# A change to a kernel

A Trainium2 kernel in raw Bass. Each change is traced through the code before it is run; then its result is given, and at the end why.

## The inputs

From the reference program:

~~~python
kernel_name = 'mk_macaron_d1_jaxref_r4_a1d12e'
_drawn_inputs = setup_inputs
def setup_inputs(seed: int=0):
    np.random.seed(seed)
    _w = jnp.asarray
    def _L0_attn_setup():
        import jax, jax.numpy as jnp
        import numpy as np
        D_MODEL = 512
        key = jax.random.key(seed)
        kx, kw, kb = jax.random.split(key, 3)
        B, T, D = (4, 1024, D_MODEL)
        x = jax.random.normal(kx, (B, T, D), dtype=jnp.float32)
        scale = 1.0 / np.sqrt(D)
        W = jax.random.uniform(kw, (D, 3 * D), dtype=jnp.float32, minval=-scale, maxval=scale)
        b = jax.random.uniform(kb, (3 * D,), dtype=jnp.float32, minval=-scale, maxval=scale)
        return {'x': x, 'W': W, 'b': b}
    _L0_attn_in = _L0_attn_setup()
    def _L0_ffn_setup():
        import jax, jax.numpy as jnp
        import numpy as np
        EPS = 1e-06
        Q_B = 128.0
        def layer_norm(x):
            mean = jnp.mean(x, axis=-1, keepdims=True)
            var = jnp.var(x, axis=-1, keepdims=True)
            return (x - mean) / jnp.sqrt(var + EPS)
        def absmax_quant(x):
            gamma = jnp.max(jnp.abs(x), axis=-1, keepdims=True)
            x_hat = jnp.clip(x * Q_B / gamma, -Q_B + EPS, Q_B - EPS)
            return x_hat * gamma / Q_B
        def ternarize_weights(w):
            gamma = jnp.mean(jnp.abs(w))
            return jnp.sign(jnp.round(w / (gamma + EPS))) * gamma
        def bitlinear(x, w):
            xn = layer_norm(x)
            x_hat = xn + jax.lax.stop_gradient(absmax_quant(xn) - xn)
            w_hat = w + jax.lax.stop_gradient(ternarize_weights(w) - w)
            return jnp.einsum('bsd,od->bso', x_hat, w_hat)
        key = jax.random.key(seed)
        k1, k2, k3 = jax.random.split(key, 3)
        B, S, D = (4, 512, 512)
        x = jax.random.normal(k1, (B, S, D), dtype=jnp.float32)
        w_fc = jax.random.normal(k2, (4 * D, D), dtype=jnp.float32) / np.sqrt(D)
        w_proj = jax.random.normal(k3, (D, 4 * D), dtype=jnp.float32) / np.sqrt(4 * D)
        return {'x': x, 'w_fc': w_fc, 'w_proj': w_proj}
    _L0_ffn_in = _L0_ffn_setup()
    _d = {'L0_attn_x': _L0_attn_in['x'], 'L0_attn_W': _L0_attn_in['W'], 'L0_attn_b': _L0_attn_in['b'], 'L0_ffn_w_fc': _L0_ffn_in['w_fc'], 'L0_ffn_w_proj': _L0_ffn_in['w_proj']}
    _x0 = _d['L0_attn_x']
    _d['L0_attn_x'] = jax.random.normal(jax.random.fold_in(jax.random.key(seed), 1), (2, 2048, 512), dtype=_x0.dtype)
    del _x0
    return _d
def setup_inputs(seed=0):
    import zlib
    import numpy as np
    out = dict(_drawn_inputs(seed))
    spreads = {}
    factors = {'L0_attn_b': 8.0}
    for name, (base, spread) in spreads.items():
        noise = np.random.default_rng([zlib.crc32(name.encode()), seed]).standard_normal(out[name].shape)
        drawn = base * np.exp(spread * noise) if base else spread * noise
        out[name] = jnp.asarray(drawn.astype(out[name].dtype))
    for name, factor in factors.items():
        out[name] = (out[name] * factor).astype(out[name].dtype)
    return out
~~~

## The kernel

This version passes the check below. Parts that the changes do not touch are left out, as marked.

~~~python
from contextlib import ExitStack
import concourse.bass as bass
from concourse import mybir
F32 = mybir.dt.float32
F16 = mybir.dt.float16
ALU = mybir.AluOpType
ACT = mybir.ActivationFunctionType
AX = mybir.AxisListType
P = 128
EPS_LN = 1e-5
EPS_BIT = 1e-6
XS = 2048.0
US = 1024.0
GS = 2.0 ** -5
TS = GS * US
def wait(eng, sem, value):
    if isinstance(value, int) and value <= 0:
        return
    eng.wait_ge(sem, value)
def macaron_kernel(nc, x, WT, W, b, wfT, wpT, out):
    NB, T, D = x.shape
    F = wfT.shape[1]
    DC = D // P
    FB = F // P
    SUB = 4
    TOK = SUB * P
    NT = NB * T // TOK
    TPB = T // TOK
    LAG = 4
    STEPS = FB
    NS = NT * SUB
# ... lines 32 to 38 left out
    with ExitStack() as ctx:
        def sb(name, shape, dt=F32):
            return ctx.enter_context(nc.sbuf_tensor(name, shape, dt))
        def sem(name):
            return ctx.enter_context(nc.semaphore(name))
        X = sb("X", [P, NS, D])
# ... lines 45 to 47 left out
        qT = sb("qT", [P, 2, 2, DC, P], F16)
        G2 = sb("G2", [P, LAG, 2, TOK], F16)
        U = sb("U", [P, 2, 2, DC, D], F16)
# ... lines 51 to 57 left out
        ones32 = sb("ones32", [P, P])
# ... lines 59 to 62 left out
        def region(a, n, dt=F32):
            r = scratch[:, a:a + n]
            return r.bitcast(dt) if dt != F32 else r
        hl = region(0, 2048, F16).rearrange("p (h s d) -> p h s d", h=2, s=SUB)
        hlA = region(2048, 2048, F16).rearrange("p (h s d) -> p h s d", h=2, s=SUB)
        hlQ = region(4096, 2048, F16).rearrange("p (h s d) -> p h s d", h=2, s=SUB)
# ... lines 69 to 75 left out
        GH = region(6144, 2048, F16).rearrange("p (h c d) -> p h c d", h=2, c=DC)
# ... lines 77 to 81 left out
        def small(name, *shape):
            return sb(name, [P, *shape])
# ... lines 84 to 90 left out
        negm, negmk, nmc, m2, var, varc, veP, pwP, rzP, zP, cP = (
            small(n, SUB) for n in ("negm", "negmk", "nmc", "m2", "var", "varc", "veP", "pwP", "rzP", "zP", "cP"))
        half = small("half", SUB)
        absum = small("absum", 2, 4)
        gam = small("gam", 2)
        theta = small("theta", 2, 2)
        hscale, kap, cs, kinv = (small(n, 1) for n in ("hscale", "kap", "cs", "kinv"))
# ... lines 98 to 105 left out
        def bank(name):
            return ctx.enter_context(nc.psum_tensor(name, [P, 512], F32))
        H = [bank("H0"), bank("H1")]
        A = [bank(f"A{s}") for s in range(SUB)]
        S = [bank("S0"), bank("S1")]
        QB = S + H
# ... lines 112 to 123 left out
        tsum_ready, tsum_saved = sem("tsum_ready"), sem("tsum_saved")
        ub_chain, ub_diag, ub_row, ub_prod, ub_hi, ub_lo = (
            sem(n) for n in ("u_chain", "u_diag", "u_row", "u_prod", "u_hi", "u_lo"))
        ln_stat, ln_aggr, ln_pre, ln_pow, ln_r, ln_v, ln_hi, ln_lo = (
            {k: sem(f"{n}{k}") for k in "FAQ"} for n in
            ("ln_stat", "ln_aggr", "ln_pre", "ln_pow", "ln_r", "ln_v", "ln_hi", "ln_lo"))
        ln_mean = {k: sem(f"ln_mean{k}") for k in "FA"}
        t_ready, t_saved = sem("t_ready"), sem("t_saved")
        h_ready, gelu_done, sq_done, hi_done, lo_done, acc_done, acc_one, proj_done = (
            sem(n) for n in ("h_ready", "gelu_done", "sq_done", "hi_done", "lo_done", "acc_done",
                             "acc_one", "proj_done"))
        stat_ready, post_step, post_pre, post_pow, p_sub, x_pre, x_sub = (
            sem(n) for n in ("stat_ready", "post_step", "post_pre", "post_pow", "p_sub", "x_pre", "x_sub"))
        gram_ready, gram_saved = sem("gram_ready"), sem("gram_saved")
        mu_saved = sem("mu_saved")
        qt_ready, qt_saved, q_ready, q_mul, q_add, q_saved = (
            sem(n) for n in ("qt_ready", "qt_saved", "q_ready", "q_mul", "q_add", "q_saved"))
# ... lines 141 to 146 left out
        POST = 9
        RC = 15
# ... lines 149 to 200 left out
            def rsqrt(dst, src, pre, done, k, per=1):
                pool.wait_ge(pre, per * (k + 1))
                nc.gpsimd.tensor_tensor(dst[:], src[:], half[:], ALU.pow).then_inc(done, 1)
            def tile(n, gram, nxt):
                if gram:
                    rsqrt(pwA, veA, ln_pre["A"], ln_pow["A"], n - 1)
                if nxt:
                    rsqrt(pw, ve, ln_pre["F"], ln_pow["F"], n + 1)
                rsqrt(pwP, veP, post_pre, post_pow, n)
# ... lines 210 to 225 left out
        def _(pe):
            def transposes(i, k, src, sm_lo, dst_bank, done, chunk=0):
                ps = dst_bank[:].bitcast(F16).rearrange("p (h c t) -> p h c t", h=2, c=DC)
                pe.wait_ge(sm_lo, SUB * k + i + 1)
                for h in range(2):
                    for c in range(DC):
                        last = nc.tensor.transpose(ps[:, h, c, :], src[:, h, i, c * P:(c + 1) * P], id16[:])
                last.then_inc(done, 1)
            def fc(n, b):
                B = FB * n + b
                wait(pe, gelu_done, B - 1)
                for c in range(DC):
                    for h in range(2):
                        last = nc.tensor.matmul(H[b % 2][:], wf[:, c, b * P:(b + 1) * P], xT[:, h, c, :],
                                                start=(c == 0 and h == 0), stop=(c == DC - 1 and h == 1))
                last.then_inc(h_ready, 1)
            def proj(n, b):
                pe.wait_ge(lo_done, FB * n + b + 1)
                if b == 0:
                    wait(pe, x_sub, SUB * n)
                for s in range(SUB):
                    for h in range(2):
                        last = nc.tensor.matmul(A[s][:], G2[:, b % LAG, h, s * P:(s + 1) * P], wp[:, b, :],
                                                start=(b == 0 and h == 0), stop=(b == FB - 1 and h == 1))
                    if b == FB - 1:
                        last.then_inc(p_sub, 1)
                if b < FB - 1:
                    last.then_inc(proj_done, 1)
            def gram(n, m):
                if m == 0:
                    pe.wait_ge(ln_lo["A"], SUB * n)
                if m < 2 and n_has_q[0]:
                    pe.wait_ge(q_mul, SUB * (n - (NT - 1)) + 3 + m)
                if m >= 2:
                    pe.wait_ge(gram_saved, DC * (n - 1) + m - 1)
                w = D - m * P
                g = S[m % 2]
                for s in range(SUB):
                    for i, (l, r) in enumerate(((0, 0), (0, 1), (1, 0))):
                        last = nc.tensor.matmul(g[:, 0:w], hlA[:, l, s, m * P:(m + 1) * P],
                                                hlA[:, r, s, m * P:D],
                                                start=(s == 0 and i == 0), stop=(s == SUB - 1 and i == 2))
                if m == DC - 1:
                    for c in range(DC):
                        for s in range(SUB):
                            for h in range(2):
                                last = nc.tensor.matmul(g[:, 256 + c:257 + c], hlA[:, h, s, c * P:(c + 1) * P],
                                                        ones16[:, 0:1], start=(s == 0 and h == 0),
                                                        stop=(s == SUB - 1 and h == 1))
                last.then_inc(gram_ready, 1)
            def q_transpose(n, s):
                m = n - (NT - 1)
                if s >= 2:
                    pe.wait_ge(q_mul, SUB * m + s - 1)
                transposes(s, m, hlQ, ln_lo["Q"], S[s % 2], qt_ready)
            def q_product(n, s):
                m = n - (NT - 1)
                pe.wait_ge(qt_saved, SUB * m + s + 1)
                for c in range(DC):
                    for i, (l, r) in enumerate(((0, 0), (0, 1), (1, 0))):
                        last = nc.tensor.matmul(S[s % 2][:], qT[:, s % 2, l, c, :], U[:, 0, r, c, :],
                                                start=(c == 0 and i == 0), stop=(c == DC - 1 and i == 2))
                last.then_inc(q_ready, 1)
            n_has_q = [False]
            def tile(n, with_gram, with_q, nxt, hooks=None):
                n_has_q[0] = with_q
                for b in range(LAG):
                    if b == 0:
                        pe.wait_ge(t_saved, SUB * (n + 1))
                    if hooks:
                        hooks(b)
                    fc(n, b)
                    if with_q and b == 0:
                        q_transpose(n, 0)
                        q_transpose(n, 1)
                    if with_q and b >= 2:
                        q_product(n, b - 2)
                for b in range(LAG, STEPS):
                    if hooks:
                        hooks(b)
                    fc(n, b)
                    if hooks and (b - LAG) % 4 == 0:
                        pe.wait_ge(tern_p, (b - LAG) // 4 + 1)
                    proj(n, b - LAG)
                    if with_q:
                        if b in (5, 6):
                            q_transpose(n, b - 3)
                        if b in (7, 8):
                            q_product(n, b - 5)
                    if with_gram and 10 <= b < 14:
                        gram(n, b - 10)
                for i in range(SUB):
                    if nxt:
                        if i < 2:
                            if with_gram:
                                pe.wait_ge(gram_saved, DC * (n - 1) + 3 + i)
                            elif with_q:
                                pe.wait_ge(q_mul, SUB * (n - (NT - 1)) + 3 + i)
                            elif hooks:
                                pe.wait_ge(tsum_saved, 1)
                        elif i == 2:
                            pe.wait_ge(t_saved, SUB * (n + 1) + 1)
                        else:
                            pe.wait_ge(post_step, POST * n + 4)
                        transposes(i, n + 1, hl, ln_lo["F"], S[i % 2], t_ready)
                    if i == 2:
                        stats(n, nxt)
                    if hooks and i == 0:
                        pe.wait_ge(tern_p, 4)
                    proj(n, FB - LAG + i)
            def stats(n, nxt):
                pe.wait_ge(acc_done, FB * (n + 1))
                if nxt:
                    pe.wait_ge(t_saved, SUB * (n + 1) + 2)
                for j, a in enumerate((acc1, acc2)):
                    for s in range(SUB):
                        last = nc.tensor.matmul(S[1][:, SUB * j + s:SUB * j + s + 1], a[:, s * P:(s + 1) * P],
                                                ones32[:, 0:1], start=True, stop=True)
                last.then_inc(stat_ready, 1)
            def quad(o, n):
                pe.wait_ge(g_lo, DC * (o + 1))
                pe.wait_ge(t_saved, SUB * (n + 2))
                for h in range(2):
                    ps = S[h][:].bitcast(F16)
                    k = 0
                    for i in range(DC - 1):
                        for j in range(i + 1, DC):
                            last = nc.tensor.transpose(ps[:, k * P:(k + 1) * P], GH[:, h, i, j * P:(j + 1) * P],
                                                       id16[:])
                            k += 1
                    last.then_inc(gt_ready, 1)
                for g in range(DC):
                    m = DC - 1 - g
                    if g == 1:
                        pe.wait_ge(gt_saved, 2 * (o + 1))
                    for j, r in ((1, 0), (0, 1)):
                        r += 2 if g % 2 == 0 else 0
                        if g >= 2:
                            pe.wait_ge(gu_saved, 2 * (DC * o + g - 2) + r % 2 + 1)
                        for c in reversed(range(DC)) if g else range(DC):
                            first_c = DC - 1 if g else 0
                            last_c = DC - 1 - first_c
                            for i, (l, h) in enumerate(((0, 0), (0, 1), (1, 0))):
                                last = nc.tensor.matmul(QB[r][:], GH[:, l, c, m * P:(m + 1) * P], U[:, j, h, c, :],
                                                        start=(c == first_c and i == 0),
                                                        stop=(c == last_c and i == 2))
                        last.then_inc(gu_ready, 1)
                pe.wait_ge(qd, 6 * DC * (o + 1))
                for r in range(6):
                    a = (sums[:, r, :] if r < 4 else more[:, r - 4, :])
                    for c in range(DC):
                        last = nc.tensor.matmul(S[0][:, DC * r + c:DC * r + c + 1], a[:, c * P:(c + 1) * P],
                                                ones32[:, 0:1], start=True, stop=True)
                last.then_inc(red_ready, 1)
                if n >= NT - 2:
                    pe.wait_ge(red_saved, o + 1)
            def rows(o, n):
                pe.wait_ge(t_saved, SUB * (n + 2))
                for j in range(2):
                    pe.wait_ge(s_diag, 2 * o + j + 1)
                    for c in range(DC):
                        last = nc.tensor.matmul(S[j][:, c * P:(c + 1) * P], ones32[:], diag[:, j, c, :],
                                                start=True, stop=True)
                    last.then_inc(s_row, 1)
                pe.wait_ge(s_saved, 2 * (o + 1))
            pe.wait_ge(const_ready, 7)
            for i in range(SUB):
                if i >= 2:
                    pe.wait_ge(t_saved, i - 1)
                transposes(i, 0, hl, ln_lo["F"], S[i % 2], t_ready)
            pe.wait_ge(abs_dve, 2)
            pe.wait_ge(abs_act, 2)
            nc.tensor.matmul(H[0][:, 0:4], ones32[:], absum[:, 0, :], start=True, stop=True
                             ).then_inc(total_ready, 1)
            def first(b):
                if b % 4 == 0:
                    pe.wait_ge(tern_f, b // 4 + 1)
                if b == 4:
                    pe.wait_ge(abs_dve, 4)
                    pe.wait_ge(abs_act, 4)
                    nc.tensor.matmul(A[0][:, 0:4], ones32[:], absum[:, 1, :], start=True, stop=True
                                     ).then_inc(total_ready, 1)
                    pe.wait_ge(scal, 8)
                if b in (8, 9):
                    j = b - 8
                    pe.wait_ge(ub_diag, j + 1)
                    for c in range(DC):
                        last = nc.tensor.matmul(S[j][:, c * P:(c + 1) * P], ones32[:], diag[:, j, c, :],
                                                start=True, stop=True)
                    last.then_inc(ub_row, 1)
                if b == 12:
                    pe.wait_ge(ub_prod, 8)
                    pe.wait_ge(tern_p, 4)
                    for c in range(FB):
                        last = nc.tensor.matmul(S[1][:], ones16[:], wp[:, c, :], start=(c == 0),
                                                stop=(c == FB - 1))
                    last.then_inc(tsum_ready, 1)
# ... lines 423 to 439 left out
        def _(act):
            def ln_wait(kind, k, half, before=None):
                if half:
                    act.wait_ge(ln_lo[kind], SUB * k + 2)
                else:
                    if kind == "F":
# ... lines 446 to 448 left out
                    if before:
                        act.wait_ge(*before)
            def ln_rows(kind, k, t, dst, half):
                buf = ub if kind == "Q" else vb
                for s in (2 * half, 2 * half + 1):
# ... lines 454 to 458 left out
                                         ).then_inc(ln_v[kind], 1)
                for s in (2 * half, 2 * half + 1):
                    act.wait_ge(ln_v[kind], SUB * k + s + 1)
                    nc.scalar.activation(dst[:, 0, s, :], buf[:, s % 2, :], ACT.Copy).then_inc(ln_hi[kind], 1)
            def save_transposed(i, k, dst, ready, done):
                act.wait_ge(ready, SUB * k + i + 1)
                nc.scalar.activation(dst, S[i % 2][:].bitcast(F16).rearrange("p (h c t) -> p h c t", h=2, c=DC),
                                     ACT.Copy).then_inc(done, 1)
            def gelu(n, b):
                B = FB * n + b
                act.wait_ge(h_ready, B + 1)
                wait(act, acc_done, B - 1)
                nc.scalar.activation(gf[:, b % 2, :], H[b % 2][:], ACT.Gelu, scale=hscale[:, 0:1]
                                     ).then_inc(gelu_done, 1)
            def split(n, b, rows):
                B = FB * n + b
                act.wait_ge(gelu_done, B + 1)
                if b >= LAG:
                    act.wait_ge(proj_done, (FB - 1) * n + b - LAG + 1)
                else:
                    wait(act, p_sub, SUB * n)
                nc.scalar.activation(G2[:, b % LAG, 0, :], gf[:, b % 2, :], ACT.Copy, scale=kap[:, 0:1]
                                     ).then_inc(hi_done, 1)
                wait(act, acc_done, B - 1)
                if rows:
                    kind, k, t, dst, half, before = rows
                    ln_wait(kind, k, half, before)
                nc.scalar.activation(sq[:, b % 2, :], gf[:, b % 2, :], ACT.Square).then_inc(sq_done, 1)
            def tile(n, with_gram, with_q, nxt, hooks=None, next_q=True):
                m = n - (NT - 1)
                t = n + 1 - NT if with_q else n + 1
                f = 12 if with_q else 11
                for b in range(STEPS + 1):
                    if b < STEPS:
                        gelu(n, b)
                    rows = []
                    if with_q and next_q and b in (11, 13):
                        rows = ["Q", m + 1, m + 1, hlQ, (b - 11) // 2, (q_saved, SUB * (m + 1))]
                    if with_gram and b in (4, 6):
                        rows = ["A", n - 1, n - 1, hlA, (b - 4) // 2, (ln_lo["F"], SUB * (n + 1))]
                    if nxt and b in (f, f + 2):
                        rows = ["F", n + 1, t, hl, (b - f) // 2,
                                (ln_lo["A"], SUB * n) if with_gram else (ln_lo["F"], SUB * (n + 1))]
                    if b:
                        split(n, b - 1, rows)
                    if rows:
                        ln_rows(*rows[:-1])
                    if hooks:
                        hooks(b)
                    if with_q:
                        for s in {1: (0, 1), 6: (2,), 7: (3,)}.get(b, ()):
                            act.wait_ge(qt_ready, SUB * m + s + 1)
                            if s >= 2:
                                act.wait_ge(q_ready, SUB * m + s - 1)
                            nc.scalar.activation(qT[:, s % 2], S[s % 2][:].bitcast(F16).rearrange(
                                "p (h c t) -> p h c t", h=2, c=DC), ACT.Copy).then_inc(qt_saved, 1)
                if nxt:
                    for i in range(SUB):
                        if i == 0:
                            act.wait_ge(h_ready, FB * (n + 1))
                        save_transposed(i, n + 1, xT[:, :, :, i * P:(i + 1) * P], t_ready, t_saved)
            act.wait_ge(s_x[0], 16)
# ... lines 521 to 526 left out
            for c in (1, 3):
                act.wait_ge(s_wf[c], 16)
                nc.scalar.activation(dump[:, 1024 * (c - 1):1024 * (c + 1)], wf_st[:, c, :], ACT.Abs,
                                     accum_out=absum[:, 0, c:c + 1]).then_inc(abs_act, 1)
            act.wait_ge(abs_act, 2)
            for c in (1, 3):
                act.wait_ge(s_wp[c], 16)
                nc.scalar.activation(dump[:, 1024 * (c - 1):1024 * (c + 1)].rearrange("p (c d) -> p c d", d=D),
                                     wp_st[c // 2][:, 4 * (c % 2):4 * (c % 2) + 4, :], ACT.Abs,
                                     accum_out=absum[:, 1, c:c + 1]).then_inc(abs_act, 1)
            act.wait_ge(abs_act, 4)
            act.wait_ge(scal, 5)
            def first(b):
                if 9 <= b < 13:
                    for i in (2 * (b - 9), 2 * (b - 9) + 1):
                        act.wait_ge(ub_prod, i + 1)
                        nc.scalar.activation(U[:, i // 4, 0, i % 4, :], ub[:, i % 2, :], ACT.Copy
                                             ).then_inc(ub_hi, 1)
# ... lines 545 to 550 left out
            def quad(o):
                act.wait_ge(gt_ready, 2 * o + 1)
                k = 0
                for i in range(DC - 1):
                    w = DC - 1 - i
                    last = nc.scalar.activation(
                        GH[:, 0, i + 1:DC, i * P:(i + 1) * P],
                        S[0][:].bitcast(F16)[:, k * P:(k + w) * P].rearrange("p (c d) -> p c d", c=w), ACT.Copy)
                    k += w
                last.then_inc(gt_saved, 1)
# ... lines 561 to 576 left out
        def _(dve):
            V = nc.vector
            def ln_stats(kind, k, s, row):
                V.bn_stats((st if kind == "F" else stA)[:, s, :], X[:, row, :]).then_inc(ln_stat[kind], 1)
            def ln_var(kind, k, t):
                stats = st if kind == "F" else stA
                A0 = 5 * k
                dve.wait_ge(ln_stat[kind], SUB * (k + 1))
                V.tensor_tensor(msum[:], stats[:, :, 1], stats[:, :, 4], ALU.add).then_inc(ln_aggr[kind], 1)
                V.tensor_tensor(mdif[:], stats[:, :, 1], stats[:, :, 4], ALU.subtract).then_inc(ln_aggr[kind], 1)
                V.tensor_tensor(vsum[:], stats[:, :, 2], stats[:, :, 5], ALU.add).then_inc(ln_aggr[kind], 1)
                dve.wait_ge(ln_aggr[kind], A0 + 2)
                V.scalar_tensor_tensor(vdif[:], mdif[:], D / 4.0, mdif[:], ALU.mult, ALU.mult
                                       ).then_inc(ln_aggr[kind], 1)
                mean = mF[:] if kind == "F" else mA[:]
                V.tensor_scalar(mean, msum[:], 0.5, None, ALU.mult).then_inc(ln_mean[kind], 1)
                dve.wait_ge(ln_aggr[kind], A0 + 4)
                V.tensor_tensor(vtot[:], vsum[:], vdif[:], ALU.add).then_inc(ln_aggr[kind], 1)
                dve.wait_ge(ln_aggr[kind], A0 + 5)
                if kind == "A":
                    V.tensor_scalar(veA[:], vtot[:], 1.0 / D, EPS_LN, ALU.mult, ALU.add).then_inc(ln_pre["A"], 1)
                else:
                    V.tensor_scalar(ve[:], vtot[:], (1.0 + EPS_BIT) / D, EPS_LN * EPS_BIT, ALU.mult, ALU.add
                                    ).then_inc(ln_pre["F"], 1)
                    V.reciprocal(rz[:], vtot[:]).then_inc(ln_r["F"], 1)
            def ln_scale(kind, k, t):
                if kind == "A":
                    dve.wait_ge(ln_pow["A"], k + 1)
                    V.tensor_scalar(rA[:, bass.ts(t, SUB)], pwA[:], XS, None, ALU.mult).then_inc(ln_r["A"], 1)
                    dve.wait_ge(ln_r["A"], 2 * k + 1)
                    dve.wait_ge(ln_mean["A"], k + 1)
                    V.scalar_tensor_tensor(nbA[:, bass.ts(t, SUB)], mA[:], -1.0, rA[:, bass.ts(t, SUB)],
                                           ALU.mult, ALU.mult).then_inc(ln_r["A"], 1)
                else:
                    dve.wait_ge(ln_r["F"], 4 * k + 1)
                    V.tensor_tensor(zz[:], rz[:], vtot[:], ALU.mult).then_inc(ln_r["F"], 1)
                    dve.wait_ge(ln_r["F"], 4 * k + 2)
                    dve.wait_ge(ln_pow["F"], k + 1)
                    V.scalar_tensor_tensor(rf[:], pw[:], XS, zz[:], ALU.mult, ALU.mult).then_inc(ln_r["F"], 1)
                    dve.wait_ge(ln_r["F"], 4 * k + 3)
                    dve.wait_ge(ln_mean["F"], k + 1)
                    V.scalar_tensor_tensor(nbF[:], mF[:], -1.0, rf[:], ALU.mult, ALU.mult).then_inc(ln_r["F"], 1)
            def ln_low(kind, k, s, dst):
                buf = ub if kind == "Q" else vb
                dve.wait_ge(ln_hi[kind], SUB * k + s + 1)
                dve.wait_ge(ln_v[kind], SUB * k + s + 1)
                V.tensor_tensor(dst[:, 1, s, :], buf[:, s % 2, :], dst[:, 0, s, :], ALU.subtract
                                ).then_inc(ln_lo[kind], 1)
            def ln_lows(kind, k, half, dst):
                ln_low(kind, k, 2 * half, dst)
                ln_low(kind, k, 2 * half + 1, dst)
            def hidden(n, b):
                B = FB * n + b
                dve.wait_ge(hi_done, B + 1)
                V.scalar_tensor_tensor(G2[:, b % LAG, 1, :], gf[:, b % 2, :], kap[:, 0:1], G2[:, b % LAG, 0, :],
                                       ALU.mult, ALU.subtract).then_inc(lo_done, 1)
                if b == 0:
                    V.tensor_copy(acc1[:], gf[:, 0, :]).then_inc(acc_one, 1)
                else:
                    dve.wait_ge(acc_one, B)
                    V.tensor_tensor(acc1[:], acc1[:], gf[:, b % 2, :], ALU.add).then_inc(acc_one, 1)
                dve.wait_ge(sq_done, B + 1)
                if b == 0:
                    V.tensor_copy(acc2[:], sq[:, 0, :]).then_inc(acc_done, 1)
                else:
                    dve.wait_ge(acc_done, B)
                    V.tensor_tensor(acc2[:], acc2[:], sq[:, b % 2, :], ALU.add).then_inc(acc_done, 1)
            def post_scalars(n):
                P0 = POST * n
                dve.wait_ge(stat_ready, n + 1)
                V.tensor_scalar(negm[:], S[1][:, 0:SUB], -1.0 / F, None, ALU.mult).then_inc(post_step, 1)
                V.tensor_scalar(negmk[:], S[1][:, 0:SUB], -1.0 / F, kap[:, 0:1], ALU.mult, ALU.mult
                                ).then_inc(post_step, 1)
                dve.wait_ge(post_step, P0 + 1)
                V.tensor_tensor(m2[:], negm[:], negm[:], ALU.mult).then_inc(post_step, 1)
                dve.wait_ge(post_step, P0 + 3)
                V.scalar_tensor_tensor(var[:], S[1][:, SUB:2 * SUB], 1.0 / F, m2[:], ALU.mult, ALU.subtract
                                       ).then_inc(post_step, 1)
                dve.wait_ge(post_step, P0 + 4)
                V.tensor_scalar(veP[:], var[:], 0.0, EPS_BIT, ALU.max, ALU.add).then_inc(post_pre, 1)
                V.tensor_scalar(varc[:], var[:], 0.0, None, ALU.max).then_inc(post_step, 1)
                dve.wait_ge(post_step, P0 + 5)
                V.reciprocal(rzP[:], varc[:]).then_inc(post_step, 1)
                dve.wait_ge(post_step, P0 + 6)
                V.tensor_tensor(zP[:], rzP[:], varc[:], ALU.mult).then_inc(post_step, 1)
            def post_rows(n, t):
                dve.wait_ge(post_step, POST * n + 7)
                dve.wait_ge(post_pow, n + 1)
                V.scalar_tensor_tensor(cP[:], pwP[:], cs[:, 0:1], zP[:], ALU.mult, ALU.mult
                                       ).then_inc(post_step, 1)
                dve.wait_ge(post_step, POST * n + 8)
                V.tensor_tensor(nmc[:], negmk[:], cP[:], ALU.mult).then_inc(post_step, 1)
                dve.wait_ge(post_step, POST * (n + 1))
                for s in range(SUB):
                    row = SUB * t + s
                    V.scalar_tensor_tensor(X[:, row, :], Tsum[:], nmc[:, s:s + 1], X[:, row, :],
                                           ALU.mult, ALU.add).then_inc(x_pre, 1)
                for s in range(SUB):
                    row = SUB * t + s
                    dve.wait_ge(x_pre, SUB * n + s + 1)
                    dve.wait_ge(p_sub, SUB * n + s + 1)
                    V.scalar_tensor_tensor(X[:, row, :], A[s][:], cP[:, s:s + 1], X[:, row, :],
                                           ALU.mult, ALU.add).then_inc(x_sub, 1)
            def gram_add(n, m):
# ... lines 681 to 685 left out
                V.scalar_tensor_tensor(Gacc[:, m, m * P:D], S[m % 2][:, 0:w], GS / XS / XS, Gacc[:, m, m * P:D],
                                       ALU.mult, ALU.add).then_inc(gram_saved, 1)
            def q_add_rows(n, s):
                m = n - (NT - 1)
                row = SUB * m + s
                k = SUB * m + s
                dve.wait_ge(q_ready, k + 1)
                if s >= 2:
                    dve.wait_ge(q_saved, k - 1)
                V.tensor_tensor(ub[:, s % 2, :], S[s % 2][:], Srow[:], ALU.mult).then_inc(q_mul, 1)
                V.tensor_tensor(X[:, row, :], X[:, row, :], Brow[:], ALU.add).then_inc(q_add, 1)
                dve.wait_ge(q_mul, k + 1)
                dve.wait_ge(q_add, k + 1)
                V.tensor_tensor(X[:, row, :], X[:, row, :], ub[:, s % 2, :], ALU.add).then_inc(q_saved, 1)
            def tile(n, with_gram, with_q, nxt, hooks=None, next_q=True):
                m = n - (NT - 1)
                t = n + 1 - NT if with_q else n + 1
                f = 12 if with_q else 11
                if hooks is None:
                    post_rows(n - 1, n - 1 if with_gram else n - 1 - NT)
                for b in range(STEPS):
                    if with_gram and b == 0:
                        dve.wait_ge(x_sub, SUB * n)
                    if with_q and b in (5, 9):
                        dve.wait_ge(q_saved, SUB * m + (2 if b == 5 else 4))
                    hidden(n, b)
                    if hooks:
                        hooks(b)
                    if with_q:
                        if next_q and b in (11, 13):
                            ln_lows("Q", m + 1, (b - 11) // 2, hlQ)
                        if b in (2, 3, 7, 8):
                            q_add_rows(n, (2, 3, 7, 8).index(b))
                    if with_gram:
                        if b < 2:
                            for s in (2 * b, 2 * b + 1):
                                ln_stats("A", n - 1, s, SUB * (n - 1) + s)
                        if b == 1:
                            ln_var("A", n - 1, n - 1)
                        if b == 2:
                            ln_scale("A", n - 1, n - 1)
                        if b in (4, 6):
                            ln_lows("A", n - 1, (b - 4) // 2, hlA)
                        if 10 <= b < 14:
                            gram_add(n, b - 10)
                    if nxt:
                        s01, s23 = (5, 9) if with_q else (7, 8)
                        if b in (s01, s23):
                            for s in ((0, 1) if b == s01 else (2, 3)):
                                ln_stats("F", n + 1, s, SUB * t + s)
                        if b == s23:
                            ln_var("F", n + 1, t)
                        if b == f - 2:
                            ln_scale("F", n + 1, t)
                        if b in (f, f + 2):
                            ln_lows("F", n + 1, (b - f) // 2, hl)
                post_scalars(n)
            V.memset(Gacc[:], 0.0).then_inc(g_zero, 1)
            V.memset(mu[:], 0.0).then_inc(g_zero, 1)
            dve.wait_ge(s_x[0], 16)
            for s in range(SUB):
                ln_stats("F", 0, s, s)
# ... lines 748 to 751 left out
            for c in (0, 2):
                dve.wait_ge(s_wf[c], 16)
                V.tensor_reduce(absum[:, 0, c:c + 1], wf_st[:, c, :], AX.X, ALU.add, apply_absolute_value=True
                                ).then_inc(abs_dve, 1)
            def thresholds(j, total):
                dve.wait_ge(total_ready, j + 1)
                V.tensor_reduce(gam[:, j:j + 1], total, AX.X, ALU.add).then_inc(scal, 1)
                dve.wait_ge(scal, 1 if j == 0 else 7)
                V.tensor_scalar(gam[:, j:j + 1], gam[:, j:j + 1], 1.0 / (D * F), None, ALU.mult).then_inc(scal, 1)
                dve.wait_ge(scal, 2 if j == 0 else 8)
                V.tensor_scalar(theta[:, j, 0:1], gam[:, j:j + 1], EPS_BIT, 0.5, ALU.add, ALU.mult
                                ).then_inc(neg_ready, 1)
                V.tensor_scalar(theta[:, j, 1:2], gam[:, j:j + 1], EPS_BIT, -0.5, ALU.add, ALU.mult
                                ).then_inc(neg_ready, 1)
                dve.wait_ge(neg_ready, 2 * (j + 1))
            def ternary(j, i, src, dst, below, done):
                V.tensor_scalar(below, src, theta[:, j, 1:2], None, ALU.is_lt).then_inc(done[0], 1)
                dve.wait_ge(done[0], i + 1)
                V.scalar_tensor_tensor(dst, src, theta[:, j, 0:1], below, ALU.is_gt, ALU.subtract
                                       ).then_inc(done[1], 1)
            below_done = neg_ready
            thresholds(0, H[0][:, 0:4])
            dve.wait_ge(scal, 2)
            V.tensor_scalar(hscale[:], gam[:, 0:1], 1.0 / XS, None, ALU.mult).then_inc(scal, 1)
            V.tensor_scalar(kinv[:], gam[:, 0:1], 1.0 / 64, None, ALU.mult).then_inc(scal, 1)
            dve.wait_ge(scal, 4)
            V.reciprocal(kap[:], kinv[:]).then_inc(scal, 1)
            below = wp[:].rearrange("p c d -> p (c d)")[:, 0:2048].rearrange("p (c d) -> p c d", c=DC)
            for i in range(4):
# ... lines 781 to 785 left out
                V.scalar_tensor_tensor(wf[:, :, cols], wf_st[:, :, cols], theta[:, 0, 0:1], below,
                                       ALU.is_gt, ALU.subtract).then_inc(tern_f, 1)
            for c in (0, 2):
                dve.wait_ge(s_wp[c], 16)
                V.tensor_reduce(absum[:, 1, c:c + 1], wp_st[c // 2][:, 4 * (c % 2):4 * (c % 2) + 4, :], AX.XY,
                                ALU.add, apply_absolute_value=True).then_inc(abs_dve, 1)
            dve.wait_ge(scal, 5)
            V.tensor_scalar(cs[:], gam[:, 0:1], 0.5 / 64, None, ALU.mult).then_inc(scal, 1)
            def first(b):
                if b == 0:
                    dve.wait_ge(total_ready, 2)
                    V.tensor_reduce(gam[:, 1:2], A[0][:, 0:4], AX.X, ALU.add).then_inc(scal, 1)
                    dve.wait_ge(scal, 7)
                    V.tensor_scalar(gam[:, 1:2], gam[:, 1:2], 1.0 / (D * F), None, ALU.mult).then_inc(scal, 1)
                    dve.wait_ge(scal, 8)
                    V.tensor_scalar(theta[:, 1, 0:1], gam[:, 1:2], EPS_BIT, 0.5, ALU.add, ALU.mult
                                    ).then_inc(thr_p, 1)
                    V.tensor_scalar(theta[:, 1, 1:2], gam[:, 1:2], EPS_BIT, -0.5, ALU.add, ALU.mult
                                    ).then_inc(thr_p, 1)
                    dve.wait_ge(scal, 6)
                    V.tensor_tensor(cs[:], cs[:], gam[:, 1:2], ALU.mult).then_inc(thr_p, 1)
                    dve.wait_ge(thr_p, 3)
                if b < 4:
                    i = b
                    src = wp_st[i // 2][:, 4 * (i % 2):4 * (i % 2) + 4, :]
                    lowv = low16[:]
                    wait(dve, tern_p, i)
                    V.tensor_scalar(lowv, src, theta[:, 1, 1:2], None, ALU.is_lt).then_inc(thr_p, 1)
                    dve.wait_ge(thr_p, 3 + i + 1)
                    V.scalar_tensor_tensor(wp[:, 4 * i:4 * i + 4, :], src, theta[:, 1, 0:1], lowv,
                                           ALU.is_gt, ALU.subtract).then_inc(tern_p, 1)
                if b == 4:
                    dve.wait_ge(s_WT, 16)
                    dve.wait_ge(s_b, 16)
                    V.tensor_reduce(acol[:], WT_st, AX.X, ALU.max, apply_absolute_value=True
                                    ).then_inc(ub_chain, 1)
                    V.tensor_reduce(babs[:], bcol[:, 0:8].rearrange("p (c a) -> p c a", a=1), AX.X, ALU.max,
                                    apply_absolute_value=True).then_inc(ub_chain, 1)
                    dve.wait_ge(ub_chain, 2)
                    V.tensor_tensor(acol[:], acol[:], babs[:], ALU.max).then_inc(ub_chain, 1)
                    dve.wait_ge(ub_chain, 3)
                    V.reciprocal(ra[:], acol[:]).then_inc(ub_chain, 1)
                    dve.wait_ge(ub_chain, 4)
                    V.tensor_scalar(raS[:], ra[:], US, None, ALU.mult).then_inc(ub_chain, 1)
                    V.tensor_tensor(bn[:], bcol[:, 0:8], ra[:], ALU.mult).then_inc(ub_chain, 1)
                    dve.wait_ge(ub_chain, 6)
                if b == 5:
                    for j in range(2):
                        for c in range(DC):
                            last = V.tensor_scalar(diag[:, j, c, :], id32[:], raS[:, 4 * j + c:4 * j + c + 1], None,
                                                   ALU.mult)
                        last.then_inc(ub_diag, 1)
                if 7 <= b < 11:
                    if b == 7:
                        dve.wait_ge(s_W, 16)
                    for i in (2 * (b - 7), 2 * (b - 7) + 1):
                        j, c = i // 4, i % 4
                        dve.wait_ge(ub_row, j + 1)
                        if i >= 2:
                            dve.wait_ge(ub_lo, i - 1)
                        V.tensor_tensor(ub[:, i % 2, :], S[j][:], W_st[:, c, j, :], ALU.mult
                                        ).then_inc(ub_prod, 1)
            def first_all(b):
                first_low(b)
                first(b)
                if b == 12:
                    dve.wait_ge(tsum_ready, 1)
                    V.tensor_copy(Tsum[:], S[1][:]).then_inc(tsum_saved, 1)
# ... lines 854 to 924 left out
                def chain(ins):
                    c0[0] += 1
                    ins.then_inc(red_chain, 1)
                    dve.wait_ge(red_chain, c0[0])
                def chain_v(ins):
                    c1[0] += 1
                    ins.then_inc(sc_chain, 1)
                    dve.wait_ge(sc_chain, c1[0])
# ... lines 933 to 966 left out
            def quad_rows(o):
                for j, row in ((0, Srow), (1, Brow)):
                    dve.wait_ge(s_row, 2 * o + j + 1)
                    V.tensor_copy(row[:], S[j][:]).then_inc(s_saved, 1)
                dve.wait_ge(s_saved, 2 * (o + 1))
# ... lines 972 to 990 left out
def kernel(L0_attn_x, L0_attn_W, L0_attn_b, L0_ffn_w_fc, L0_ffn_w_proj):
# ... lines 992 to 1003 left out
    args = [nc.dram_tensor(n, a.shape, F32, kind="ExternalInput").ap() for n, a in arrays.items()]
    out = nc.dram_tensor("out", arrays["x"].shape, F32, kind="ExternalOutput").ap()
# ... lines 1006 to 1008 left out
~~~

## The check

Each version is built for the chip and then run in the instruction-level simulator with its race detector on. The run must end, and the outputs must be finite and agree with the reference within bounds. A version can fail by a data race, a semaphore race, a deadlock, NaN or inf, wrong values, a read of memory that it has not written, or a refusal by the build. The simulator fills memory that was never written with NaN and refuses most reads of bytes that still belong to an earlier tile.

## Change 1, to the kernel above

~~~diff
--- before.py
+++ after.py
@@ -289,17 +289,18 @@
             n_has_q = [False]
             def tile(n, with_gram, with_q, nxt, hooks=None):
                 n_has_q[0] = with_q
+                if with_q:
+                    pe.wait_ge(post_step, POST * (n - 1) + 4)
+                    q_transpose(n, 0)
+                    q_transpose(n, 1)
                 for b in range(LAG):
                     if b == 0:
                         pe.wait_ge(t_saved, SUB * (n + 1))
                     if hooks:
                         hooks(b)
                     fc(n, b)
-                    if with_q and b == 0:
-                        q_transpose(n, 0)
-                        q_transpose(n, 1)
-                    if with_q and b >= 2:
-                        q_product(n, b - 2)
+                    if with_q and b in (1, 2):
+                        q_product(n, b - 1)
                 for b in range(LAG, STEPS):
                     if hooks:
                         hooks(b)
@@ -315,36 +316,36 @@
                     if with_gram and 10 <= b < 14:
                         gram(n, b - 10)
                 for i in range(SUB):
-                    if nxt:
-                        if i < 2:
-                            if with_gram:
-                                pe.wait_ge(gram_saved, DC * (n - 1) + 3 + i)
-                            elif with_q:
-                                pe.wait_ge(q_mul, SUB * (n - (NT - 1)) + 3 + i)
-                            elif hooks:
-                                pe.wait_ge(tsum_saved, 1)
-                        elif i == 2:
-                            pe.wait_ge(t_saved, SUB * (n + 1) + 1)
-                        else:
-                            pe.wait_ge(post_step, POST * n + 4)
-                        transposes(i, n + 1, hl, ln_lo["F"], S[i % 2], t_ready)
-                    if i == 2:
-                        stats(n, nxt)
                     if hooks and i == 0:
                         pe.wait_ge(tern_p, 4)
+                    if i == 3:
+                        stats(n, nxt)
                     proj(n, FB - LAG + i)
+                    if nxt and i < 2:
+                        if i == 0:
+                            if with_gram:
+                                pe.wait_ge(gram_saved, DC * n)
+                            if with_q:
+                                pe.wait_ge(q_mul, SUB * (n - (NT - 2)))
+                            if hooks:
+                                pe.wait_ge(tsum_saved, 1)
+                        else:
+                            pe.wait_ge(gelu_done, FB * (n + 1))
+                        for j in (2 * i, 2 * i + 1):
+                            transposes(j, n + 1, hl, ln_lo["F"], QB[j], t_ready)
             def stats(n, nxt):
                 pe.wait_ge(acc_done, FB * (n + 1))
                 if nxt:
-                    pe.wait_ge(t_saved, SUB * (n + 1) + 2)
+                    pe.wait_ge(t_saved, SUB * (n + 1) + 1)
                 for j, a in enumerate((acc1, acc2)):
                     for s in range(SUB):
-                        last = nc.tensor.matmul(S[1][:, SUB * j + s:SUB * j + s + 1], a[:, s * P:(s + 1) * P],
+                        last = nc.tensor.matmul(S[0][:, SUB * j + s:SUB * j + s + 1], a[:, s * P:(s + 1) * P],
                                                 ones32[:, 0:1], start=True, stop=True)
                 last.then_inc(stat_ready, 1)
             def quad(o, n):
                 pe.wait_ge(g_lo, DC * (o + 1))
                 pe.wait_ge(t_saved, SUB * (n + 2))
+                pe.wait_ge(post_step, POST * n + 4)
                 for h in range(2):
                     ps = S[h][:].bitcast(F16)
                     k = 0
@@ -381,6 +382,7 @@
                     pe.wait_ge(red_saved, o + 1)
             def rows(o, n):
                 pe.wait_ge(t_saved, SUB * (n + 2))
+                pe.wait_ge(post_step, POST * n + 4)
                 for j in range(2):
                     pe.wait_ge(s_diag, 2 * o + j + 1)
                     for c in range(DC):
@@ -390,12 +392,10 @@
                 pe.wait_ge(s_saved, 2 * (o + 1))
             pe.wait_ge(const_ready, 7)
             for i in range(SUB):
-                if i >= 2:
-                    pe.wait_ge(t_saved, i - 1)
-                transposes(i, 0, hl, ln_lo["F"], S[i % 2], t_ready)
+                transposes(i, 0, hl, ln_lo["F"], QB[i], t_ready)
             pe.wait_ge(abs_dve, 2)
             pe.wait_ge(abs_act, 2)
-            nc.tensor.matmul(H[0][:, 0:4], ones32[:], absum[:, 0, :], start=True, stop=True
+            nc.tensor.matmul(A[1][:, 0:4], ones32[:], absum[:, 0, :], start=True, stop=True
                              ).then_inc(total_ready, 1)
             def first(b):
                 if b % 4 == 0:
@@ -462,8 +462,14 @@
                     nc.scalar.activation(dst[:, 0, s, :], buf[:, s % 2, :], ACT.Copy).then_inc(ln_hi[kind], 1)
             def save_transposed(i, k, dst, ready, done):
                 act.wait_ge(ready, SUB * k + i + 1)
-                nc.scalar.activation(dst, S[i % 2][:].bitcast(F16).rearrange("p (h c t) -> p h c t", h=2, c=DC),
+                nc.scalar.activation(dst, QB[i][:].bitcast(F16).rearrange("p (h c t) -> p h c t", h=2, c=DC),
                                      ACT.Copy).then_inc(done, 1)
+            def save_q(m, s):
+                act.wait_ge(qt_ready, SUB * m + s + 1)
+                if s >= 2:
+                    act.wait_ge(q_ready, SUB * m + s - 1)
+                nc.scalar.activation(qT[:, s % 2], S[s % 2][:].bitcast(F16).rearrange(
+                    "p (h c t) -> p h c t", h=2, c=DC), ACT.Copy).then_inc(qt_saved, 1)
             def gelu(n, b):
                 B = FB * n + b
                 act.wait_ge(h_ready, B + 1)
@@ -487,17 +493,19 @@
             def tile(n, with_gram, with_q, nxt, hooks=None, next_q=True):
                 m = n - (NT - 1)
                 t = n + 1 - NT if with_q else n + 1
-                f = 12 if with_q else 11
                 for b in range(STEPS + 1):
+                    if with_q and b == 0:
+                        save_q(m, 0)
+                        save_q(m, 1)
                     if b < STEPS:
                         gelu(n, b)
                     rows = []
-                    if with_q and next_q and b in (11, 13):
-                        rows = ["Q", m + 1, m + 1, hlQ, (b - 11) // 2, (q_saved, SUB * (m + 1))]
+                    if with_q and next_q and b in (10, 12):
+                        rows = ["Q", m + 1, m + 1, hlQ, (b - 10) // 2, (q_saved, SUB * (m + 1))]
                     if with_gram and b in (4, 6):
                         rows = ["A", n - 1, n - 1, hlA, (b - 4) // 2, (ln_lo["F"], SUB * (n + 1))]
-                    if nxt and b in (f, f + 2):
-                        rows = ["F", n + 1, t, hl, (b - f) // 2,
+                    if nxt and b in (11, 13):
+                        rows = ["F", n + 1, t, hl, (b - 11) // 2,
                                 (ln_lo["A"], SUB * n) if with_gram else (ln_lo["F"], SUB * (n + 1))]
                     if b:
                         split(n, b - 1, rows)
@@ -506,12 +514,8 @@
                     if hooks:
                         hooks(b)
                     if with_q:
-                        for s in {1: (0, 1), 6: (2,), 7: (3,)}.get(b, ()):
-                            act.wait_ge(qt_ready, SUB * m + s + 1)
-                            if s >= 2:
-                                act.wait_ge(q_ready, SUB * m + s - 1)
-                            nc.scalar.activation(qT[:, s % 2], S[s % 2][:].bitcast(F16).rearrange(
-                                "p (h c t) -> p h c t", h=2, c=DC), ACT.Copy).then_inc(qt_saved, 1)
+                        if b in (6, 7):
+                            save_q(m, b - 4)
                 if nxt:
                     for i in range(SUB):
                         if i == 0:
@@ -644,13 +648,13 @@
             def post_scalars(n):
                 P0 = POST * n
                 dve.wait_ge(stat_ready, n + 1)
-                V.tensor_scalar(negm[:], S[1][:, 0:SUB], -1.0 / F, None, ALU.mult).then_inc(post_step, 1)
-                V.tensor_scalar(negmk[:], S[1][:, 0:SUB], -1.0 / F, kap[:, 0:1], ALU.mult, ALU.mult
+                V.tensor_scalar(negm[:], S[0][:, 0:SUB], -1.0 / F, None, ALU.mult).then_inc(post_step, 1)
+                V.tensor_scalar(negmk[:], S[0][:, 0:SUB], -1.0 / F, kap[:, 0:1], ALU.mult, ALU.mult
                                 ).then_inc(post_step, 1)
                 dve.wait_ge(post_step, P0 + 1)
                 V.tensor_tensor(m2[:], negm[:], negm[:], ALU.mult).then_inc(post_step, 1)
                 dve.wait_ge(post_step, P0 + 3)
-                V.scalar_tensor_tensor(var[:], S[1][:, SUB:2 * SUB], 1.0 / F, m2[:], ALU.mult, ALU.subtract
+                V.scalar_tensor_tensor(var[:], S[0][:, SUB:2 * SUB], 1.0 / F, m2[:], ALU.mult, ALU.subtract
                                        ).then_inc(post_step, 1)
                 dve.wait_ge(post_step, P0 + 4)
                 V.tensor_scalar(veP[:], var[:], 0.0, EPS_BIT, ALU.max, ALU.add).then_inc(post_pre, 1)
@@ -700,7 +704,6 @@
             def tile(n, with_gram, with_q, nxt, hooks=None, next_q=True):
                 m = n - (NT - 1)
                 t = n + 1 - NT if with_q else n + 1
-                f = 12 if with_q else 11
                 if hooks is None:
                     post_rows(n - 1, n - 1 if with_gram else n - 1 - NT)
                 for b in range(STEPS):
@@ -708,12 +711,14 @@
                         dve.wait_ge(x_sub, SUB * n)
                     if with_q and b in (5, 9):
                         dve.wait_ge(q_saved, SUB * m + (2 if b == 5 else 4))
+                    if nxt and b == 10:
+                        ln_scale("F", n + 1, t)
                     hidden(n, b)
                     if hooks:
                         hooks(b)
                     if with_q:
-                        if next_q and b in (11, 13):
-                            ln_lows("Q", m + 1, (b - 11) // 2, hlQ)
+                        if next_q and b in (10, 12):
+                            ln_lows("Q", m + 1, (b - 10) // 2, hlQ)
                         if b in (2, 3, 7, 8):
                             q_add_rows(n, (2, 3, 7, 8).index(b))
                     if with_gram:
@@ -735,10 +740,8 @@
                                 ln_stats("F", n + 1, s, SUB * t + s)
                         if b == s23:
                             ln_var("F", n + 1, t)
-                        if b == f - 2:
-                            ln_scale("F", n + 1, t)
-                        if b in (f, f + 2):
-                            ln_lows("F", n + 1, (b - f) // 2, hl)
+                        if b in (11, 13):
+                            ln_lows("F", n + 1, (b - 11) // 2, hl)
                 post_scalars(n)
             V.memset(Gacc[:], 0.0).then_inc(g_zero, 1)
             V.memset(mu[:], 0.0).then_inc(g_zero, 1)
@@ -770,7 +773,7 @@
                 V.scalar_tensor_tensor(dst, src, theta[:, j, 0:1], below, ALU.is_gt, ALU.subtract
                                        ).then_inc(done[1], 1)
             below_done = neg_ready
-            thresholds(0, H[0][:, 0:4])
+            thresholds(0, A[1][:, 0:4])
             dve.wait_ge(scal, 2)
             V.tensor_scalar(hscale[:], gam[:, 0:1], 1.0 / XS, None, ALU.mult).then_inc(scal, 1)
             V.tensor_scalar(kinv[:], gam[:, 0:1], 1.0 / 64, None, ALU.mult).then_inc(scal, 1)
~~~

### Trace

1. Hunks in order.
- PE `tile`: with q, a `post_step` wait and both first `q_transpose` calls (S0, S1) now precede the `t_saved` wait. `q_product` 0 and 1 move to b=1, 2.
- PE tail: projection first, then transposes j=0,1 into S0,S1 and j=2,3 into H0,H1 (`QB[j]`). `stats` moves to i=3.
- `stats`: writes S0 and waits for `t_saved` +1 instead of +2.
- `quad`, `rows`: extra `post_step` wait.
- Prologue: initial transposes go to the four QB banks, and the first total goes to A1.
- ACT: `save_transposed` reads `QB[i]`; new `save_q`, called at the top of the tile; Q rows at b=10,12, F rows at 11,13.
- DVE: `post_scalars` reads S0; `ln_scale("F")` at b=10 before `hidden`; lows follow ACT's indices; `thresholds` reads A1.

2. Constants. P=128 and TOK=512. x is (2, 2048, 512), so NT=8, NB=2, FB=16, SUB=4. With `m = n - (NT - 1)`, q tile m=0 is n=7 and m=7 is n=14. No buffer is added, so there is no space question.

3. Prologue. Transposes 0..3 write S0, S1, H0, H1, and ACT reads the same banks through `QB[i]`. Does fc(0,0) overwrite H0 too early? It follows `pe.wait_ge(t_saved, SUB * (n + 1))` = 4, which covers all four saves. The total in A1 is read by `thresholds` on DVE. The first projection into A1 waits `lo_done` 1, which DVE raises later in its queue, after `dve.wait_ge(scal, ...)` has seen that read complete. Closed.

4. Tail waits, middle tile n=3 with gram. Before S0/S1 are reused, PE waits `gram_saved` 12. Gram adds give 4 per tile starting at n=1, so 12 is the last add of tile 3. At n=8 the q wait is `q_mul` 4·(8−6)=8, the last multiply of m=1. Tile 0 waits `tsum_saved` 1; its S0 row product was already covered by `ub_prod` 8 in `first(12)`. H0 and H1 are written after `gelu_done` FB·(n+1), when every gelu has finished reading them. Each bank has its release.

5. Could the new tail deadlock? proj 12 needs `lo_done`, which needs ACT's split 12; that split needs `proj_done` of block 8, issued in the main loop. Gelu 14 and 15 need fc 14 and 15, both issued before the tail. F lows of tile n+1 come at DVE b=11 and 13. `stats` waits all 16 `acc_done`, then `t_saved` 4(n+1)+1, which ACT raises after its last split. No cycle appears.

6. The F/Q shift. ACT at b=11 runs split 10, whose Square may sit behind the F row wait. `hidden(n,10)` on DVE waits that Square. Does `ln_scale` come too late for it? It now precedes `hidden(n, b)` at b=10, with `ln_var` at b=9 or 8, so the scale does not depend on that Square. ACT at b=13 needs F lows of half 0, which DVE does at b=11, before `hidden` 12. Q at b=10 needs `q_saved` 4(m+1), raised at DVE b=8; Q half 1 at b=12 needs the lows of DVE b=10. The bodies of `ln_rows` and `ln_wait` are partly left out; what is printed is consistent.

7. Stats in S0. It holds transpose j=0, and ACT's save of it is awaited by +1. DVE's last read of S0 is `var`, the fourth `post_step` increment (negm, negmk, m2, var). These increments come from one strict-FIFO engine, and `dve.wait_ge(post_step, P0 + 3)` places var last, so value 9n+4 proves S0 read. At n=15 there is no transpose, and S0's previous stats were read before the `x_sub` 60 that proj(15,0) awaits. Sound.

8. Now the q transposes at the tile top, n=10, m=3. PE executes `pe.wait_ge(post_step, POST * (n - 1) + 4)` = 85, then `q_transpose(n, 0)` into S0 and `q_transpose(n, 1)` into S1. For s<2 the latter waits only `ln_lo["Q"]` 4·3+2=14. What last used S1? In tile 9's tail, `transposes(1, 10, hl, ..., QB[1], t_ready)` wrote it, and ACT's `save_transposed(1, 10, ...)` reads it and raises `t_saved` to 42. PE's own writes are in order, so the open pair is ACT's read of S1 against PE's new write.

9. Which PE wait reaches 42 before that write? `stats(9)` waits `t_saved` 41, the save of S0 only; it was +2 before the change. Projection 15 waits `lo_done` from DVE. The wait for 44 is in the loop at b=0, after both q transposes.

10. Could `post_step` 85 carry it indirectly? DVE raises it after `stat_ready` 10 and after its own `hidden(9,15)`, whose ACT inputs are `hi_done` and `sq_done` of split 15. ACT issues that split before any of the four saves. So DVE knows nothing of save 1. `ln_lo["Q"]` 14 comes from tile 9, b=10, earlier still. ACT starting in FIFO order gives no evidence to PE that the read finished.

11. Could code between tiles close it? `quad` and `rows` wait `t_saved` 4(n+2), which would cover the tile following them. The driver lines are left out. With two batches, one `quad` and one `rows` per batch cover at most four of the eight q tiles, and nothing printed gives the others a wait. In the old text the q transposes followed the t_saved wait at b=0, which covered S1.

12. The overlap is in bank S1, all quadrants: ACT reads while PE writes. The Trainium skill's PSUM page makes two engines on one bank and quadrant a collision that the hardware does not arbitrate. By timing, ACT's second save may usually finish during stats and projection, so values may come out right; the ordering is still missing.

13. Remaining places. `save_q(m, 0)` reads S0 after `qt_ready`; qT slot 0 was last read by PE's earlier q product, which precedes this `qt_ready`. `q_product` 0 at b=1 waits `qt_saved`, and ACT saves before its gelu, so there is no cycle. `quad` and `rows` wait all saves and the stats read.

14. Weighing: no deadlock, illegal operand or unwritten read turns up. The one fault is S1 at the head of a q tile: PE's second q transpose is not ordered behind ACT's save of transpose 1. A detector working from semaphore order should report it at the first q tile without a preceding `quad` or `rows`. The forecast is a data race; the doubt is the unseen driver.

Verdict before the run: it fails with a data race (chance of passing: 17 in 100).

### Result

The version failed with a data race.

~~~text
PsumBankConflict: PSUM bank conflict (core 0): PE WRITE(S1) and the earlier Activation READ(S1) both use PSUM bank 7, partitions 0-31, and nothing orders them: the earlier instruction is Activation instruction #581 and engine PE is only synchronized with Activation instructions through #580.
Prior Instruction I-5189 : ACT Activation wait:S[t_ready]>=R[Activation_tmp_5066] out=[dt.float16@xT_set+128:[[4096, 128], [512, 8], [1, 128]]] in=[dt.float16@S1_set:[[1024, 128], [1, 1024]], 0, 1, 0] func=ActivationFunctionType.Copy  update:S[t_saved]++1
Current Instruction I-1808 :  PE Matmult wait:S[ln_loQ]>=R[PE_tmp_1805] out=[dt.float16@S1_set:[[1024, 128], [1, 128]]] in=[dt.float16@id16_set:[[128, 128], [1, 128]], dt.float16@scratch_set+8704:[[20480, 128], [1, 128]]] start_tensor_calc=True stop_tensor_calc=True is_transpose=True tile_size=(128, 128) tile_position=(0, 0) 
~~~

## Trying a fix

Steps 8 to 10 found this fault. The message's Activation #581 is ACT's save of transpose 1 from S1 (bank 7), with `t_saved` update; I-1808 is PE's second q transpose into S1, synchronized only through #580. PE must wait for `t_saved` SUB * n + 2 before it.

~~~diff
--- before.py
+++ after.py
@@ -292,4 +292,5 @@
                 if with_q:
                     pe.wait_ge(post_step, POST * (n - 1) + 4)
+                    pe.wait_ge(t_saved, SUB * n + 2)
                     q_transpose(n, 0)
                     q_transpose(n, 1)
~~~

Save i of tile n raises `t_saved` to SUB * n + i + 1, so the new wait covers both S banks and leaves H0 and H1 to the wait inside the loop. PE issued the transposes before it, and ACT saves them before `save_q`, so no cycle arises. The q transposes still precede the full save wait. The remaining risk is a second fault behind the left-out driver or row helpers; the printed bank and buffer handovers look complete. Chance of passing: 86 in 100.

The patched version passed the check.

The pass bears out that the added wait orders S1's reuse, and the check found no second fault; the patched version was not run on a chip. It cures the fault but adds more order than needed: placed ahead of `q_transpose(n, 0)`, it holds the S0 transpose for save 1 too, giving up that overlap. Placing it between the two calls would keep it; restoring +2 in `stats` is another place. Restoring +2 was not run.

## Why change 1 failed

The deciding rule, from the Trainium skill's PSUM page, is that the hardware does not arbitrate two engines on one bank and quadrant. Before the change, the b=0 wait for all four saves stood ahead of both q transposes. On a chip, a real overlap would collide, or the transposed tokens could be overwritten before they are saved; whether ACT would in practice finish first was not measured.

The trace in hindsight. The forecast was right. Steps 8 to 10 decided it: at n=10 the `post_step` wait is 9·9+4=85, `ln_lo["Q"]` 14, save 1 raises `t_saved` to 42, `stats(9)` waits only 41, and the wait for 44 comes after the q transposes. These numbers recount correctly, and the patched version's added wait is 42 at n=10.

The first result settles the doubt of steps 11 and 14 that unseen driver lines might supply the order: for at least one q tile they do not. Which tile failed is not named. Step 11's count of at most four covered tiles rests on left-out driver lines, as does step 14's choice of the first failing tile. Step 6 leans on partly omitted `ln_rows` and `ln_wait`. The trace named no second fault, and the patched version's pass showed none.

To carry over. When a PSUM write is moved ahead of a wait, or a wait's count is lowered, check each reused bank separately: the waits ahead of the write must order it after every other engine's earlier accesses to that bank in the quadrants it writes. A third engine's signal counts only if it was itself ordered after the access, directly or through a chain of waits.
